# A change to a kernel

A Trainium2 kernel in Tile. Each change is traced through the code before it is run; then its result is given, and at the end why.

## The kernel

This version passes the check below. Parts that the changes do not touch are left out, as marked.

~~~python
from contextlib import ExitStack
import concourse.bass as bass
import concourse.tile as tile
from concourse import mybir
from concourse.bass import ts
from concourse.masks import make_identity
from concourse._compat import with_exitstack
F32 = mybir.dt.float32
AF = mybir.ActivationFunctionType
ALU = mybir.AluOpType
AX = mybir.AxisListType
PSUM = bass.MemoryType.PSUM
DRAM = bass.MemoryType.DRAM
P = 128
T = 512
NB = T // P
EPS = 1e-5
NORM_MIN = 1e-12
TOP_K = 6
BIG = 1610612736.0
I32 = mybir.dt.int32
PAD = -1.2345678e33
GONE = -3.0e38
def alive(gen):
    try:
        next(gen)
    except StopIteration:
        return False
    return True
def rounds(k):
    for _ in range(k):
        yield
def beside(gens, gap):
    gens, going, wait = list(gens), [], 0
    while gens or going:
        going = [g for g in going if alive(g)]
        if gens and wait <= 0:
            g = gens.pop(0)
            wait = gap
            if alive(g):
                going.append(g)
        wait -= 1
        if gens or going:
            yield
# ... lines 45 to 65 left out
):
    nc = tc.nc
    L, D = x.shape
    KD = D // P
    DI = w_dt_t.shape[0]
    M = DI // P
    G = M // 2
    NS = a_log.shape[1]
    TAPS = w_conv.shape[1]
    H = TAPS - 1
    SIZES = [T // 2] + [T] * (L // T - 1) + [T // 2]
    NC = len(SIZES)
    AT = [sum(SIZES[:c]) for c in range(NC)]
    E = router_t.shape[1]
    IS = sh_gate_t.shape[1]
    NSH = IS // P
    ID = D
    WT = D + 1
    RW = WT + E
    LANES = 3
    AHEAD = 2
    BANKS = 3
    SLOTS = (L - SIZES[-1]) * TOP_K // P + E - 1
    SLOTS += SLOTS % 2
    DUMMY = float(SLOTS * P)
    QC = -(-SLOTS // P)
    full = [max(0, (AT[c + 1] * TOP_K // P - (E - 1)) // 2 * 2) for c in range(NC - 1)]
    full[NC - 2] = SLOTS
    def blocks(c):
        return SIZES[c] // P
    const = ctx.enter_context(tc.tile_pool(name="const", bufs=1))
    stat = ctx.enter_context(tc.tile_pool(name="stat", bufs=1))
    q1 = ctx.enter_context(tc.tile_pool(name="q1", bufs=1))
    q2 = ctx.enter_context(tc.tile_pool(name="q2", bufs=2))
    dram = ctx.enter_context(tc.tile_pool(name="dram", bufs=2, space=DRAM))
    dr1 = ctx.enter_context(tc.tile_pool(name="dr1", bufs=1, space=DRAM))
    ps_m = ctx.enter_context(tc.tile_pool(name="ps_m", bufs=BANKS, space=PSUM))
    ctx.enter_context(tc.manual_schedule())
    held = [0]
    def room():
        while held[0] >= BANKS:
            yield
    def bank(name):
        held[0] += 1
        return ps_m.tile([P, T], F32, tag="mm", name=name)
    def free():
        held[0] -= 1
    threads = []
    def step():
        threads[:] = [g for g in threads if alive(g)]
    def drain(*gens):
        while any(g in threads for g in gens):
            step()
    ident = const.tile([P, P], F32, tag="ident", name="ident")
    make_identity(nc, ident)
    def normalize(rows, name):
        n = len(rows)
        mv = stat.tile([P, 16, 2], F32, tag="mv", name=f"mv_{name}", bufs=2)[:, :n]
        for b, row in enumerate(rows):
            st = stat.tile([P, 6], F32, tag="bn", name=f"bn_{name}_{b}", bufs=2)
            nc.vector.bn_stats(st, row)
            nc.vector.bn_aggr(mv[:, b, :], st)
        rstd = stat.tile([P, 16], F32, tag="rstd", name=f"rstd_{name}", bufs=2)[:, :n]
        nc.vector.tensor_scalar_add(rstd, mv[:, :, 1], EPS)
        yield
        nc.scalar.activation(rstd, rstd, AF.Sqrt)
        yield
        nc.vector.reciprocal(rstd, rstd)
        shift = stat.tile([P, 16], F32, tag="shift", name=f"shift_{name}", bufs=2)[:, :n]
        nc.vector.scalar_tensor_tensor(
            shift, mv[:, :, 0], -1.0, rstd, ALU.mult, ALU.mult
        )
        yield
        for b, row in enumerate(rows):
            nc.scalar.activation(
                row, row, AF.Identity, bias=shift[:, b : b + 1], scale=rstd[:, b : b + 1]
            )
    def load_expert_constants():
        nc.sync.dma_start(rw, router_t.rearrange("(k p) e -> p k e", p=P))
        nc.sync.dma_start(sbias, score_bias.partition_broadcast(P))
        nc.sync.dma_start(sg_w, sh_gate_t.rearrange("(k p) i -> p k i", p=P))
        nc.sync.dma_start(su_w, sh_up_t.rearrange("(k p) i -> p k i", p=P))
        nc.sync.dma_start(sd_w, sh_down_t.rearrange("(k p) d -> p k d", p=P))
        nc.vector.tensor_scalar_mul(sd_w, sd_w, 0.5)
    rw = const.tile([P, KD, E], F32, tag="rw", name="rw")
    sbias = const.tile([P, E], F32, tag="sbias", name="sbias")
    sg_w = const.tile([P, KD, IS], F32, tag="sg_w", name="sg_w")
    su_w = const.tile([P, KD, IS], F32, tag="su_w", name="su_w")
    sd_w = const.tile([P, NSH, D], F32, tag="sd_w", name="sd_w")
    ones = const.tile([P, P], F32, tag="ones", name="ones")
    nc.vector.memset(ones, 1.0)
    upto = const.tile([P, P], F32, tag="upto", name="upto")
# ... lines 158 to 161 left out
    rows_i = const.tile([P, L // P + 1], I32, tag="rows_i", name="rows_i")
    nc.gpsimd.iota(rows_i, pattern=[[P, L // P + 1]], base=0, channel_multiplier=1)
    place_i = const.tile([P, QC], I32, tag="place_i", name="place_i")
    nc.gpsimd.iota(place_i, pattern=[[P * P, QC]], base=0, channel_multiplier=P)
    place = const.tile([P, QC], F32, tag="place", name="place")
    nc.vector.tensor_copy(place, place_i)
    expert_i = const.tile([P, E], I32, tag="expert_i", name="expert_i")
    nc.gpsimd.iota(expert_i, pattern=[[1, E]], base=0, channel_multiplier=0)
    expert_no = const.tile([P, E], F32, tag="expert_no", name="expert_no")
    nc.vector.tensor_copy(expert_no, expert_i)
    rows_f = const.tile([P, L // P + 1], F32, tag="rows_f", name="rows_f")
    nc.vector.tensor_copy(rows_f, rows_i)
    blank = const.tile([P, RW], F32, tag="blank", name="blank")
    nc.vector.memset(blank, 0.0)
    nc.vector.tensor_copy(blank[:, ID : ID + 1], rows_f[:, L // P : L // P + 1])
    run = const.tile([P, E], F32, tag="run", name="run")
    given = const.tile([P, E], F32, tag="given", name="given")
    done = const.tile([P, E], F32, tag="done", name="done")
    opened = const.tile([P, E], F32, tag="opened", name="opened")
    total = const.tile([P, 2], F32, tag="total", name="total")
    lst = const.tile([P, 2, QC], F32, tag="lst", name="lst")
    for t in (run, given, done, opened, total, lst):
        nc.vector.memset(t, 0.0)
    xs = dr1.tile([(SLOTS + 1) * P, RW], F32, tag="xs", name="xs")
    acc = [dr1.tile([L + P, D], F32, tag=f"acc{i}", name=f"acc_{i}") for i in range(LANES)]
    def bound(c):
        return AT[c + 1] * TOP_K // P + E - 1 if c < NC - 2 else SLOTS + 1
    cleared_for = []
    def blanked(lo, hi, c):
        for j in range(lo, hi, 4):
            k = min(j + 4, hi)
            i = nc.sync.dma_start(
                xs[j * P : k * P, :].rearrange("(j p) f -> p j f", p=P),
                blank.unsqueeze(1).to_broadcast([P, k - j, RW]),
            )
            for v in puts + reads:
                tc.declare_no_dep(i.ins, v, reason="tiles not begun")
            cleared_for.append((c, i.ins))
            yield
    def cleared():
        for i in range(LANES):
            for lo in range(0 if i else L, L + P, T):
                hi = min(lo + T, L + P)
                nc.sync.dma_start(
                    acc[i][lo:hi, :].rearrange("(j p) f -> p j f", p=P),
                    blank[:, :D].unsqueeze(1).to_broadcast([P, (hi - lo) // P, D]),
                )
                yield
    row_of, x1T_of, hms_of, puts_of = {}, {}, {}, {}
    z_done, copied, turned_out = set(), set(), set()
    puts, reads, adds = [], [], []
    def prepare(c):
        nb, Tc = blocks(c), SIZES[c]
        row = row_of[c]
        x1T = q1.tile([P, KD, T], F32, tag="x1T", name=f"x1T_{c}")
        prob = stat.tile([P, NB, E], F32, tag="prob", name=f"prob_{c}")[:, :nb]
        mask = stat.tile([P, NB, E], F32, tag="mask", name=f"mask_{c}")[:, :nb]
        hms = []
        x1T_of[c], hms_of[c] = x1T, hms
        def turned(k):
            yield from room()
            pt = bank(f"pt_{c}_{k}")
            for b in range(nb):
                nc.tensor.transpose(pt[:, ts(b, P)], row[:, b, ts(k, P)], ident)
            yield
            nc.scalar.copy(x1T[:, k, :Tc], pt[:, :Tc])
            free()
        yield from beside([turned(k) for k in range(KD)], 1)
# ... lines 230 to 244 left out
        mx = stat.tile([P, NB], F32, tag="mx", name=f"mx_{c}")[:, :nb]
# ... lines 246 to 251 left out
        sm = stat.tile([P, NB], F32, tag="sm", name=f"sm_{c}")[:, :nb]
# ... lines 253 to 255 left out
        score = stat.tile([P, NB, E + 2], F32, tag="score", name=f"score_{c}")[:, :nb]
        left = stat.tile([P, NB, E + 2], F32, tag="left", name=f"left_{c}")[:, :nb]
        top = stat.tile([P, NB, 8], F32, tag="top", name=f"top_{c}")[:, :nb]
# ... lines 259 to 270 left out
        sm = stat.tile([P, NB], F32, tag="psm", name=f"psm_{c}")[:, :nb]
# ... lines 272 to 274 left out
        nc.vector.tensor_mul(
            row[:, :nb, WT:RW], prob, sm.unsqueeze(2).to_broadcast([P, nb, E])
        )
        if c < NC - 1:
            yield from ranked(c, mask)
        def shared(i):
            yield from room()
            pg = bank(f"spg_{c}_{i}")
            for k in range(KD):
                nc.tensor.matmul(
                    pg[:, :Tc], sg_w[:, k, ts(i, P)], x1T[:, k, :Tc],
                    start=(k == 0), stop=(k == KD - 1),
                )
            yield
            gt = q1.tile([P, T], F32, tag="sg", name=f"sg_{c}_{i}")[:, :Tc]
            nc.scalar.activation(gt, pg[:, :Tc], AF.Tanh, scale=0.5)
            yield
            hm = q2.tile([P, T], F32, tag="shm", name=f"shm_{c}_{i}")[:, :Tc]
            nc.vector.scalar_tensor_tensor(hm, gt, 1.0, pg[:, :Tc], ALU.add, ALU.mult)
            free()
            yield from room()
            pu = bank(f"spu_{c}_{i}")
            for k in range(KD):
                nc.tensor.matmul(
                    pu[:, :Tc], su_w[:, k, ts(i, P)], x1T[:, k, :Tc],
                    start=(k == 0), stop=(k == KD - 1),
                )
            yield
            yield
            nc.vector.tensor_mul(hm, hm, pu[:, :Tc])
            free()
            hms.append(hm)
        for i in range(NSH):
            yield from shared(i)
        if c == NC - 1:
            return
        for h in range(nb // 2):
            yield
            yield from room()
            po = bank(f"spo_{c}_{h}").rearrange("p (b d) -> p b d", d=D)
            for b in range(2):
# ... lines 316 to 322 left out
            base = q1.tile([P, 2, D], F32, tag="base", name=f"base_{c}_{h}")
# ... lines 324 to 332 left out
    def ranked(c, mask):
        nb = blocks(c)
        at = stat.tile([P, NB, 8], I32, tag="at", name=f"at_{c}")[:, :nb]
        def sm_tile(what, shape=None):
            return stat.tile(shape or [P, E], F32, tag=what, name=f"{what}_{c}")
        before = sm_tile("before", [P, NB, E])[:, :nb]
# ... lines 339 to 356 left out
        up, down = sm_tile("up"), sm_tile("down")
        half = (P - 1) / 2.0
        nc.vector.tensor_scalar(up, pc, half, BIG, ALU.add, ALU.add)
        nc.vector.tensor_scalar_add(up, up, -BIG)
        if c < NC - 2:
            nc.vector.tensor_scalar(down, pc, -half, BIG, ALU.add, ALU.add)
            nc.vector.tensor_scalar_add(down, down, -BIG)
        else:
            nc.vector.tensor_copy(down, up)
        new, end, start = sm_tile("new"), sm_tile("end"), sm_tile("start")
# ... lines 367 to 378 left out
        def wide(t):
            return t.unsqueeze(1).to_broadcast([P, nb, E])
# ... lines 381 to 392 left out
        part, fin = sm_tile("part"), sm_tile("fin")
# ... lines 394 to 400 left out
        base, first = sm_tile("base_e"), sm_tile("first")
# ... lines 402 to 419 left out
        def wide_q(t):
            return t.unsqueeze(1).to_broadcast([P, QC, E])
# ... lines 422 to 428 left out
        li = stat.tile([P, 2, QC], I32, tag="li", name=f"li_{c}")
# ... lines 430 to 442 left out
        order = dram.tile([2, QC * P], I32, tag="order", name=f"order_{c}")
# ... lines 444 to 446 left out
    def copies(c, at):
        row, n = row_of[c], 0
        for b in range(blocks(c)):
            for k in range(TOP_K):
# ... lines 451 to 454 left out
                i = nc.gpsimd.indirect_dma_start(
                    out=xs,
                    out_offset=bass.IndirectOffsetOnAxis(ap=at[:, b, k : k + 1], axis=0),
                    in_=row[:, b, :],
                    in_offset=None,
                )
# ... lines 461 to 471 left out
    def behind_puts(ins, c):
# ... lines 473 to 479 left out
        for name in puts_of[c]:
            tc.add_manual_dep(
# ... lines 482 to 485 left out
    def loaded(c, j, weights):
# ... lines 487 to 500 left out
        xt = q2.tile([P, 2, D + 1], F32, tag="xt", name=f"xt_{j}", bufs=3)
        wt = q2.tile([P, 2], F32, tag="wt", name=f"wt_{j}", bufs=8)
        gu, dn = [], []
        for i in range(2):
# ... lines 505 to 515 left out
            t = weights.tile([P, KD, 2 * P], F32, tag="gu", name=f"gu_{j + i}", bufs=6)
# ... lines 517 to 520 left out
            t = weights.tile([P, D], F32, tag="dn", name=f"dn_{j + i}", bufs=8)
            nc.sync.dma_start(t, down_t[bass.ds(e, 1), :, :].rearrange("o p d -> p (o d)"))
            dn.append(t)
        return xt, wt, gu, dn
    def turned_rows(j, xt):
        yield from room()
        pt = bank(f"pt_{j}")
        pt4 = pt.rearrange("p (i k t) -> p i k t", i=2, k=KD)
        for i in range(2):
            for k in range(KD):
                nc.tensor.transpose(pt4[:, i, k, :], xt[:, i, ts(k, P)], ident)
        yield
        xT = q2.tile([P, 2, KD, P], F32, tag="xsT", name=f"xsT_{j}")
        nc.scalar.copy(xT.rearrange("p i k t -> p (i k t)"), pt)
        free()
        no = q2.tile([P, 2], I32, tag="no", name=f"no_{j}", bufs=8)
        nc.scalar.copy(no, xt[:, :, D])
        turned_out.add(j)
        yield
        return xT, no
    def added(j, po, wt, no):
        yt = q2.tile([P, 2, D], F32, tag="yt", name=f"yt_{j}")
        for i in range(2):
            nc.scalar.mul(yt[:, i, :], po[:, i, :], wt[:, i : i + 1])
        free()
        yield
        for i in range(2):
            yield
            a = nc.gpsimd.indirect_dma_start(
                out=acc[(j + i) % LANES],
                out_offset=bass.IndirectOffsetOnAxis(ap=no[:, i : i + 1], axis=0),
                in_=yt[:, i, :],
                in_offset=None,
                compute_op=ALU.add,
            )
            adds.append(a.ins)
    def pair(j, xt, wt, gu, dn):
        xT, no = yield from turned_rows(j, xt)
        yield from room()
        pg = bank(f"pg_{j}").rearrange("p (h i t) -> p h i t", h=2, i=2)
        for h in range(2):
            for i in range(2):
                for k in range(KD):
                    nc.tensor.matmul(
                        pg[:, h, i, :], gu[i][:, k, ts(h, P)], xT[:, i, k, :],
                        start=(k == 0), stop=(k == KD - 1),
                    )
        yield
        gt = q2.tile([P, 2, P], F32, tag="gt", name=f"gt_{j}")
        nc.scalar.activation(gt, pg[:, 0, :, :], AF.Tanh, scale=0.5)
        yield
        hm = q2.tile([P, 2, P], F32, tag="hm", name=f"hm_{j}")
        nc.vector.scalar_tensor_tensor(gt, gt, 1.0, pg[:, 0, :, :], ALU.add, ALU.mult)
        nc.vector.tensor_mul(hm, gt, pg[:, 1, :, :])
        free()
        yield
        yield from room()
        po = bank(f"po_{j}").rearrange("p (i d) -> p i d", i=2)
        for i in range(2):
            nc.tensor.matmul(po[:, i, :], hm[:, i, :], dn[i], start=True, stop=True)
        yield
        yield from added(j, po, wt, no)
    def tiles(c, gap, js, weights, one):
        while c not in copied:
            yield
        if c == NC - 2:
            yield from rounds(4)
        st, going = {}, []
        for i in range(len(js) + AHEAD if js else 0):
            while i > 2 and i < len(js) and js[i - 3] not in turned_out:
                yield
            if i < len(js):
                st[i] = loaded(c, js[i], weights)
            k = i - AHEAD
            if 0 <= k < len(js):
                g = one(js[k], *st.pop(k))
                going.append(g)
                threads.append(g)
            yield from rounds(gap)
        while any(g in threads for g in going):
            yield
    def stage(c):
        return list(range(full[c - 1] if c else 0, full[c], 2))
    EARLY = 8
    with ExitStack() as c1:
        wp = c1.enter_context(tc.tile_pool(name="w1", bufs=1))
        p1 = c1.enter_context(tc.tile_pool(name="p1", bufs=1))
        p2 = c1.enter_context(tc.tile_pool(name="p2", bufs=2))
        p3 = c1.enter_context(tc.tile_pool(name="p3", bufs=3))
        qw = c1.enter_context(tc.tile_pool(name="qw", bufs=6))
        ps_y = c1.enter_context(tc.tile_pool(name="ps_y", bufs=1, space=PSUM))
        ps_a = c1.enter_context(tc.tile_pool(name="ps_a", bufs=3, space=PSUM))
        x_in = {}
        def load_x(c):
            t = p1.tile([P, NB, D], F32, tag="x", name=f"x_{c}")[:, : blocks(c)]
            nc.sync.dma_start(
                t, x[AT[c] : AT[c] + SIZES[c], :].rearrange("(b p) d -> p b d", p=P)
            )
            x_in[c] = t
        wcv = wp.tile([P, M, TAPS], F32, tag="wcv", name="wcv")
        nc.scalar.dma_start(wcv, w_conv.rearrange("(m p) k -> p m k", p=P))
        load_x(0)
        w_in = wp.tile([P, KD, 2 * DI], F32, tag="w_in", name="w_in")
        w_in_v = w_in_t.rearrange("(k p) o -> p k o", p=P)
        nc.sync.dma_start(w_in[:, :, :DI], w_in_v[:, :, :DI])
        bcv = wp.tile([P, M], F32, tag="bcv", name="bcv")
        bdt = wp.tile([P, M], F32, tag="bdt", name="bdt")
# ... lines 628 to 630 left out
        aneg = wp.tile([P, M, NS], F32, tag="aneg", name="aneg")
        nc.scalar.dma_start(aneg, a_log.rearrange("(m p) n -> p m n", p=P))
        w_bc = wp.tile([P, M, 2 * NS], F32, tag="w_bc", name="w_bc")
        nc.sync.dma_start(w_bc, w_bc_t.rearrange("(k p) o -> p k o", p=P))
        w_dt = wp.tile([P, M, DI], F32, tag="w_dt", name="w_dt")
        nc.sync.dma_start(w_dt, w_dt_t.rearrange("(k p) o -> p k o", p=P))
        nc.sync.dma_start(w_in[:, :, DI:], w_in_v[:, :, DI:])
        w_out = wp.tile([P, M, D], F32, tag="w_out", name="w_out")
        nc.sync.dma_start(w_out, w_out_t.rearrange("(k p) o -> p k o", p=P))
        taps = wp.tile([P, M, TAPS, P], F32, tag="taps", name="taps")
# ... lines 641 to 643 left out
        xin = wp.tile([P, M, H + T], F32, tag="xin", name="xin")
        nc.vector.memset(xin[:, :, :H], 0.0)
        hlast = wp.tile([P, NS, M], F32, tag="hlast", name="hlast")
# ... lines 647 to 650 left out
        def front(c, gap):
            nb, Tc = blocks(c), SIZES[c]
            xT = p2.tile([P, KD, T], F32, tag="xT", name=f"xT_{c}")
            xT_of[c] = xT
            def turned(k):
                yield from room()
                pt = bank(f"pxt_{c}_{k}")
                for b in range(nb):
                    nc.tensor.transpose(pt[:, ts(b, P)], x_in[c][:, b, ts(k, P)], ident)
                yield
                nc.scalar.copy(xT[:, k, :Tc], pt[:, :Tc])
                free()
# ... lines 663 to 669 left out
            u = p2.tile([P, M, T], F32, tag="u", name=f"u_{c}")[:, :, :Tc]
# ... lines 671 to 710 left out
            bc = p2.tile([2 * NS, T], F32, tag="bc", name=f"bc_{c}", bufs=1)[:, :Tc]
            nc.scalar.copy(bc, pb[: 2 * NS, :])
            free()
            dt = p2.tile([P, M, T], F32, tag="dt", name=f"dt_{c}")[:, :, :Tc]
            e = p1.tile([P, M, T], F32, tag="e", name=f"e_{c}")[:, :, :Tc]
            dt_of[c] = dt
            def stepped(m):
# ... lines 718 to 730 left out
                w = q1.tile([P, T], F32, tag="sg", name=f"w_{c}_{m}")[:, :Tc]
# ... lines 732 to 738 left out
            bcd = dram.tile([2 * NS, T], F32, tag="bcd", name=f"bcd_{c}")[:, :Tc]
# ... lines 740 to 749 left out
        def gate(c):
            while c - 1 not in z_done and c:
                yield
            z = p1.tile([P, NB, DI], F32, tag="z", name=f"z_{c}")[:, : blocks(c)]
            z_of[c] = z
            def projected(b):
                yield from room()
                pz = bank(f"pz_{c}_{b}")
                for k in range(KD):
                    nc.tensor.matmul(
                        pz, xT_of[c][:, k, ts(b, P)], w_in[:, k, DI:],
                        start=(k == 0), stop=(k == KD - 1),
                    )
                yield
                nc.scalar.copy(z[:, b, :], pz)
                free()
            yield from beside([projected(b) for b in range(blocks(c))], 2)
        def last_gate():
            yield from gate(NC - 1)
            yield
            nc.scalar.activation(z_of[NC - 1], z_of[NC - 1], AF.Silu)
            gated.add(NC - 1)
        def tail(c):
            nb = blocks(c)
            row = q1.tile([P, NB, RW], F32, tag="row", name=f"row_{c}")
            row_of[c] = row
            nc.sync.dma_start(
                row[:, :nb, :D],
                x[AT[c] : AT[c] + SIZES[c], :].rearrange("(b p) d -> p b d", p=P),
            )
            while (c, G - 1) not in multiplied:
                yield
            z = z_of[c]
            def turned(b, gts):
                yield from room()
                pg = bank(f"pgt_{c}_{b}")
                for k in range(M):
                    nc.tensor.transpose(pg[:, ts(k, P)], z[:, b, ts(k, P)], ident)
                yield
                gt = q2.tile([P, T], F32, tag="shm", name=f"gyt_{c}_{b}")
                nc.scalar.copy(gt, pg)
                free()
                gts[b] = gt
            for h in range(nb // 2):
                gts = {}
                yield from beside([turned(b, gts) for b in (2 * h, 2 * h + 1)], 1)
                yield
                yield from room()
                po = bank(f"px1_{c}_{h}").rearrange("p (b d) -> p b d", d=D)
                for b in range(2):
                    for k in range(M):
                        nc.tensor.matmul(
                            po[:, b, :], gts[2 * h + b][:, ts(k, P)], w_out[:, k, :],
                            start=(k == 0), stop=(k == M - 1),
                        )
                if h == nb // 2 - 1:
                    z_done.add(c)
                yield
                yield
                part = row[:, 2 * h : 2 * h + 2, :D]
                nc.vector.tensor_add(part, po, part)
                free()
            yield from normalize([row[:, b, :D] for b in range(nb)], f"a{c}")
            yield
            yield from prepare(c)
# ... lines 815 to 818 left out
        PER = G * NS * 2
        def load_bc(s, which):
            if s >= len(units) // 2:
                return
            c, g, n, _ = units[2 * s]
            t = p3.tile(
                [P, T], F32, tag="bc"[which] + "b", name=f"{'bc'[which]}b_{c}_{g}_{n}"
            )[:, : SIZES[c]]
            nc.sync.dma_start(
                t, bcd_of[c][2 * n + which : 2 * n + which + 1, :].partition_broadcast(P)
            )
            (c_of if which else b_of)[s] = t
        def du_at(q):
            if q >= len(units):
                return
            c, g, n, i = units[q]
            du = p3.tile([P, T], F32, tag="du", name=f"du_{q}", bufs=6)[:, : SIZES[c]]
            nc.gpsimd.tensor_mul(du, u_of[c][:, 2 * g + i, :], b_of[q // 2])
            du_of[q] = du
        def exp_at(q):
            if q >= len(units):
                return
            c, g, n, i = units[q]
            m = 2 * g + i
            h = ps_a.tile([P, T], F32, tag="h", name=f"h_{q}")[:, : SIZES[c]]
            nc.scalar.activation(
                h, dt_of[c][:, m, :], AF.Exp, scale=aneg[:, m, n : n + 1]
            )
            h_of[q] = h
        def keep(q):
            c, g, n, i = units[q]
            if c + 1 < NC:
                m = 2 * g + i
                nc.scalar.copy(hlast[:, n, m : m + 1], h_of[q][:, SIZES[c] - 1 : SIZES[c]])
        pending, multiplied = [], set()
        def summed(q):
            c, g, n, i = units[q]
            nb = blocks(c)
            if n == 0 and i == 0:
                y_of[c, g] = [
                    ps_y.tile([P, 2, DI // G], F32, tag=f"y{h}", name=f"y_{c}_{g}_{h}")
                    for h in range(nb // 2)
                ]
            hc = hc_of.pop(q)
            for b in range(nb):
                nc.tensor.matmul(
                    y_of[c, g][b // 2][:, b % 2, ts(i, P)], hc[:, ts(b, P)], ident,
                    start=(n == 0 and i == 0 and b % 2 == 0),
                    stop=(n == NS - 1 and i == 1 and b % 2 == 1),
                    is_transpose=True,
                )
        def multiply(c, g):
            assert c in gated
            for h, y in enumerate(y_of.pop((c, g))):
                part = z_of[c][:, 2 * h : 2 * h + 2, ts(g, DI // G)]
                nc.vector.tensor_mul(part, y, part)
            multiplied.add((c, g))
        pt = bank("warm")
        for _ in range(8):
# ... lines 878 to 880 left out
        first = front(0, 1)
        blanks = blanked(0, bound(0), 0)
        threads.append(first)
        while first in threads:
# ... lines 885 to 900 left out
        for q, (c, g, n, i) in enumerate(units):
            if q % PER == 0:
# ... lines 903 to 909 left out
                if c + 1 < NC:
                    mains.append(front(c + 1, 3))
                else:
                    mains.append(last_gate())
                if 0 < c < NC - 1:
                    ahead = blanked(bound(c - 1), bound(c), c)
                if 2 <= c:
                    late = tiles(c - 2, 4, stage(c - 2), qw, pair)
                    threads.append(late)
                if c == NC - 1:
                    early = tiles(NC - 2, 3, stage(NC - 2)[:EARLY], qw, pair)
                    threads.append(early)
                threads.extend(mains)
            if q % 4 == 0 and 0 < c < NC - 1:
                alive(ahead)
# ... lines 925 to 937 left out
            hc = p3.tile([P, T], F32, tag="hc", name=f"hc_{q}", bufs=6)[:, : SIZES[c]]
# ... lines 939 to 949 left out
            step()
            if q % PER == PER - 6:
                drain(*mains)
            if q % PER == PER - 1 and 0 < c < NC - 1:
                assert not alive(ahead)
        while pending:
            summed(pending.pop(0))
        step()
        multiply(NC - 1, G - 1)
        last_tail = tail(NC - 1)
        threads.append(last_tail)
        drain(last_tail, late, early)
    fw = ctx.enter_context(tc.tile_pool(name="fw", bufs=1))
    f2 = ctx.enter_context(tc.tile_pool(name="f2", bufs=2))
    f3 = ctx.enter_context(tc.tile_pool(name="f3", bufs=3))
    ps_o = ctx.enter_context(tc.tile_pool(name="ps_o", bufs=1, space=PSUM))
    ps_g = ctx.enter_context(tc.tile_pool(name="ps_g", bufs=3, space=PSUM))
    EG = 4
    last = NC - 1
    nb, Tc = blocks(last), SIZES[last]
    row, x1T, hms = row_of[last], x1T_of[last], hms_of[last]
    sums = [ps_o.tile([P, T], F32, tag=f"o{b}", name=f"o_{b}")[:, :D] for b in range(nb)]
    GU = KD * 2 * P
    wall = fw.tile([P, E, GU + D], F32, tag="wall", name="wall")
    def pair_of(j, xt, wt, es, _):
        xT, no = yield from turned_rows(j, xt)
        yield from room()
        pg = bank(f"pg_{j}").rearrange("p (i h t) -> p i h t", h=2, i=2)
        for i in range(2):
            for k in range(KD):
                w = wall[:, bass.ds(es[i], 1), ts(k, 2 * P)].rearrange("p o i -> p (o i)")
                nc.tensor.matmul(
                    pg[:, i].rearrange("p h t -> p (h t)"), xT[:, i, k, :], w,
                    start=(k == 0), stop=(k == KD - 1),
                )
        yield
        gt = f3.tile([P, 2, P], F32, tag="gtr", name=f"gt_{j}")
        nc.scalar.activation(gt, pg[:, :, 0, :], AF.Tanh, scale=0.5)
        yield
        nc.vector.scalar_tensor_tensor(gt, gt, 1.0, pg[:, :, 0, :], ALU.add, ALU.mult)
        nc.vector.tensor_mul(gt, gt, pg[:, :, 1, :])
        free()
        yield
        yield from room()
        pt = bank(f"pht_{j}")
        for i in range(2):
            nc.tensor.transpose(pt[:, ts(i, P)], gt[:, i, :], ident)
        yield
        hT = f3.tile([P, 2, P], F32, tag="hT", name=f"hT_{j}")
        nc.scalar.copy(hT.rearrange("p i t -> p (i t)"), pt[:, : 2 * P])
        free()
        yield
        yield from room()
        po = bank(f"po_{j}").rearrange("p (i d) -> p i d", i=2)
        for i in range(2):
            w = wall[:, bass.ds(es[i], 1), GU:].rearrange("p o i -> p (o i)")
            nc.tensor.matmul(po[:, i, :], hT[:, i, :], w, start=True, stop=True)
        yield
        yield from added(j, po, wt, no)
    columns, through = {}, []
    def weights():
        yield from room()
        pw = bank("pw")
        for b in range(nb):
            nc.tensor.transpose(pw[:E, ts(b, P)], row[:, b, WT:RW], ident)
        yield
        ct = f2.tile([E, T], F32, tag="ct", name="ct", bufs=1)[:, :Tc]
        nc.scalar.copy(ct, pw[:E, :Tc])
        free()
        yield
        cd = dram.tile([E, T], F32, tag="cd", name="cd", bufs=1)[:, :Tc]
        nc.sync.dma_start(cd, ct)
        yield
        for e in range(0, E, EG):
            while e >= 3 * EG and e - 2 * EG - 1 not in done_with:
                yield
            cb = f2.tile([P, EG, T // 2], F32, tag="cb", name=f"cb_{e}", bufs=3)
            nc.sync.dma_start(cb, cd[e : e + EG, :].partition_broadcast(P))
            for i in range(EG):
                columns[e + i] = cb[:, i, :]
            yield
    def second(hm, w, first, final):
        for b in range(nb):
            nc.tensor.matmul(sums[b], hm[:, ts(b, P)], w, start=first, stop=final)
    def expert(e):
        while e not in columns:
            yield
        yield from room()
        pg = ps_g.tile([P, T], F32, tag="g", name=f"pg_all_{e}")[:, :Tc]
        pu = bank(f"pu_all_{e}")[:, :Tc]
        for h, p in enumerate((pg, pu)):
            for k in range(KD):
                nc.tensor.matmul(
                    p, wall[:, e, (2 * k + h) * P : (2 * k + h + 1) * P], x1T[:, k, :Tc],
                    start=(k == 0), stop=(k == KD - 1),
                )
        yield
        g = f3.tile([P, Tc], F32, tag="g", name=f"g_all_{e}")
        nc.scalar.activation(g, pg, AF.Tanh, scale=0.5)
        yield
        nc.vector.scalar_tensor_tensor(g, g, 1.0, pg, ALU.add, ALU.mult)
        nc.vector.tensor_mul(g, g, columns[e])
        hm = f3.tile([P, Tc], F32, tag="hm", name=f"hm_all_{e}")
        nc.vector.tensor_mul(hm, g, pu)
        free()
        done_with.add(e)
        yield
        through.append(e)
        second(hm, wall[:, e, GU:], False, len(through) == E)
    def walls():
        for e in range(E):
            nc.sync.dma_start(
                wall[:, e, :GU].rearrange("p (k i) -> p k i", k=KD),
                gate_up_t[e].rearrange("(k p) i -> p k i", p=P),
            )
            nc.sync.dma_start(wall[:, e, GU:], down_t[e])
            if e % 2:
                yield
        stored.append(True)
    def dense():
        for i in range(NSH):
            second(hms[i], sd_w[:, i, :], i == 0, False)
        for e in range(E):
            g = expert(e)
            threads.append(g)
            yield from rounds(2)
            while HALF <= e + 1 and rest in threads:
                yield
        while g in threads:
            yield
        yield
        o = f2.tile([P, nb, D], F32, tag="last", name="out_last", bufs=1)
        for b in range(nb):
            nc.vector.tensor_add(o[:, b, :], sums[b], row[:, b, :D])
        yield from normalize([o[:, b, :] for b in range(nb)], f"f{last}")
        yield
        nc.sync.dma_start(
            out[AT[last] :, :].rearrange("(b p) d -> p b d", p=P), o
        )
    def finish(cs):
        while rest in threads:
            yield
        loads = []
        for c in cs:
            t = [
                f2.tile([P, NB, D], F32, tag=f"out{i}", name=f"out_{c}_{i}")
                for i in range(LANES)
            ]
            for i in range(LANES):
                nc.sync.dma_start(
                    t[i][:, : blocks(c)],
                    acc[i][AT[c] : AT[c] + SIZES[c], :].rearrange("(b p) d -> p b d", p=P),
                )
            loads.append(t)
            yield
        rows = []
        for c, t in zip(cs, loads):
            yield
            a = t[0][:, : blocks(c)]
            for b in t[1:]:
                nc.vector.tensor_add(a, a, b[:, : blocks(c)])
            rows += [a[:, b, :] for b in range(blocks(c))]
        yield from normalize(rows, f"f{cs[0]}")
        yield
        for c, t in zip(cs, loads):
            nc.sync.dma_start(
                out[AT[c] : AT[c] + SIZES[c], :].rearrange("(b p) d -> p b d", p=P),
                t[0][:, : blocks(c)],
            )
    def finishes():
        for lo in range(0, last, 2):
            yield from finish(list(range(lo, min(lo + 2, last))))
    def last_tiles():
        while not stored:
            yield
        yield from tiles(NC - 2, 3, stage(NC - 2)[EARLY:], None, pair_of)
    stored, done_with = [], set()
    HALF = 14
    rest = last_tiles()
    threads += [walls(), weights(), dense(), rest, finishes()]
    while threads:
        step()
def kernel(**inputs):
    import numpy as np
    import concourse.bacc as _bacc
    import concourse.tile as _tile
    from concourse import mybir as _mybir
    from concourse.bass_utils import run_bass_kernel_spmd as _run
    a = {k: np.asarray(v) for k, v in inputs.items()}
    x = a["L0_attn_x"]
    w_bc = np.stack([a["L0_attn_W_B"], a["L0_attn_W_C"]], axis=1)
    w_bc = w_bc.reshape(-1, w_bc.shape[-1])
    ins = {
        "x": x.reshape(-1, x.shape[-1]),
        "w_in_t": a["L0_attn_W_in"].T,
        "w_conv": a["L0_attn_W_conv"][:, 0, :],
        "b_conv": a["L0_attn_b_conv"],
        "w_dt_t": a["L0_attn_W_dt"].T,
        "b_dt": a["L0_attn_b_dt"],
        "w_bc_t": w_bc.T,
        "a_log": a["L0_attn_A_log"],
        "w_out_t": a["L0_attn_W_out"].T,
        "router_t": a["L0_ffn_router_weight"].T,
        "score_bias": a["L0_ffn_e_score_bias"],
        "gate_up_t": a["L0_ffn_gate_up_proj"].transpose(0, 2, 1),
        "down_t": a["L0_ffn_down_proj"].transpose(0, 2, 1),
        "sh_gate_t": a["L0_ffn_shared_gate_w"].T,
        "sh_up_t": a["L0_ffn_shared_up_w"].T,
        "sh_down_t": a["L0_ffn_shared_down_w"].T,
    }
    nc = _bacc.Bacc("TRN2", target_bir_lowering=False, num_devices=1)
    arrays, args = {}, []
    for name, v in ins.items():
        v = np.ascontiguousarray(v)
        arrays[f"in_{name}_dram"] = v
        args.append(
            nc.dram_tensor(
                f"in_{name}_dram", v.shape, _mybir.dt.from_np(v.dtype), kind="ExternalInput"
            ).ap()
        )
    shape = ins["x"].shape
    args.append(
        nc.dram_tensor(
            "out_0_dram", shape, _mybir.dt.from_np(np.dtype("float32")), kind="ExternalOutput"
        ).ap()
    )
    with _tile.TileContext(nc) as tc:
        kernel_body(tc, *args)
    r = _run(nc, [arrays], core_ids=[0])
    return r.results[0]["out_0_dram"].reshape(x.shape)
~~~

## The check

Each version is built for the chip and then run in the instruction-level simulator with its race detector on. The run must end, and the outputs must be finite and agree with the reference within bounds. A version can fail by a data race, a semaphore race, a deadlock, NaN or inf, wrong values, a read of memory that it has not written, or a refusal by the build. The simulator fills memory that was never written with NaN and refuses most reads of bytes that still belong to an earlier tile. Tile gives a tile its slot at its first write; tiles of one tag take their slots in the order in which the code first writes them, while other ready work may be reordered; a deadlock over slots is found when the kernel is built.

## Change 1, to the kernel above

~~~diff
--- before.py
+++ after.py
@@ -75,22 +75,23 @@
     H = TAPS - 1
     SIZES = [T // 2] + [T] * (L // T - 1) + [T // 2]
     NC = len(SIZES)
-    AT = [sum(SIZES[:c]) for c in range(NC)]
+    AT = [sum(SIZES[:c]) for c in range(NC + 1)]
     E = router_t.shape[1]
     IS = sh_gate_t.shape[1]
     NSH = IS // P
     ID = D
     WT = D + 1
     RW = WT + E
-    LANES = 3
+    LANES = 4
     AHEAD = 2
     BANKS = 3
-    SLOTS = (L - SIZES[-1]) * TOP_K // P + E - 1
+    MORE = 5
+    SLOTS = L * TOP_K // P + E - 1
     SLOTS += SLOTS % 2
     DUMMY = float(SLOTS * P)
     QC = -(-SLOTS // P)
-    full = [max(0, (AT[c + 1] * TOP_K // P - (E - 1)) // 2 * 2) for c in range(NC - 1)]
-    full[NC - 2] = SLOTS
+    full = [max(0, (AT[c + 1] * TOP_K // P - (E - 1)) // 2 * 2) for c in range(NC)]
+    full[NC - 1] = SLOTS
     def blocks(c):
         return SIZES[c] // P
     const = ctx.enter_context(tc.tile_pool(name="const", bufs=1))
@@ -101,15 +102,24 @@
     dr1 = ctx.enter_context(tc.tile_pool(name="dr1", bufs=1, space=DRAM))
     ps_m = ctx.enter_context(tc.tile_pool(name="ps_m", bufs=BANKS, space=PSUM))
     ctx.enter_context(tc.manual_schedule())
-    held = [0]
+    held, turn = [0], [0]
+    pools = [ps_m] * BANKS
     def room():
-        while held[0] >= BANKS:
+        while held[0] >= len(pools):
             yield
     def bank(name):
         held[0] += 1
-        return ps_m.tile([P, T], F32, tag="mm", name=name)
+        turn[0] += 1
+        return pools[turn[0] % len(pools)].tile([P, T], F32, tag="mm", name=name)
     def free():
         held[0] -= 1
+    live = {}
+    def take(tag, n):
+        while live.get(tag, 0) >= n:
+            yield
+        live[tag] = live.get(tag, 0) + 1
+    def give(tag):
+        live[tag] -= 1
     threads = []
     def step():
         threads[:] = [g for g in threads if alive(g)]
@@ -182,10 +192,11 @@
     lst = const.tile([P, 2, QC], F32, tag="lst", name="lst")
     for t in (run, given, done, opened, total, lst):
         nc.vector.memset(t, 0.0)
+    between = const.tile([P, 1], F32, tag="between", name="between")
     xs = dr1.tile([(SLOTS + 1) * P, RW], F32, tag="xs", name="xs")
     acc = [dr1.tile([L + P, D], F32, tag=f"acc{i}", name=f"acc_{i}") for i in range(LANES)]
     def bound(c):
-        return AT[c + 1] * TOP_K // P + E - 1 if c < NC - 2 else SLOTS + 1
+        return AT[c + 1] * TOP_K // P + E - 1 if c < NC - 1 else SLOTS + 1
     cleared_for = []
     def blanked(lo, hi, c):
         for j in range(lo, hi, 4):
@@ -275,8 +286,7 @@
         nc.vector.tensor_mul(
             row[:, :nb, WT:RW], prob, sm.unsqueeze(2).to_broadcast([P, nb, E])
         )
-        if c < NC - 1:
-            yield from ranked(c, mask)
+        yield from ranked(c, mask)
         def shared(i):
             yield from room()
             pg = bank(f"spg_{c}_{i}")
@@ -306,8 +316,6 @@
             hms.append(hm)
         for i in range(NSH):
             yield from shared(i)
-        if c == NC - 1:
-            return
         for h in range(nb // 2):
             yield
             yield from room()
@@ -358,7 +366,7 @@
         half = (P - 1) / 2.0
         nc.vector.tensor_scalar(up, pc, half, BIG, ALU.add, ALU.add)
         nc.vector.tensor_scalar_add(up, up, -BIG)
-        if c < NC - 2:
+        if c < NC - 1:
             nc.vector.tensor_scalar(down, pc, -half, BIG, ALU.add, ALU.add)
             nc.vector.tensor_scalar_add(down, down, -BIG)
         else:
@@ -452,6 +460,8 @@
                 n += 1
                 if n % 3 == 0:
                     yield
+                if c == NC - 1:
+                    nc.gpsimd.memset(between, 0.0)
                 i = nc.gpsimd.indirect_dma_start(
                     out=xs,
                     out_offset=bass.IndirectOffsetOnAxis(ap=at[:, b, k : k + 1], axis=0),
@@ -523,6 +533,7 @@
             dn.append(t)
         return xt, wt, gu, dn
     def turned_rows(j, xt):
+        yield from take("xsT", 2)
         yield from room()
         pt = bank(f"pt_{j}")
         pt4 = pt.rearrange("p (i k t) -> p i k t", i=2, k=KD)
@@ -538,7 +549,8 @@
         turned_out.add(j)
         yield
         return xT, no
-    def added(j, po, wt, no):
+    def added(j, po, wt, no, lane):
+        yield from take("yt", 2)
         yt = q2.tile([P, 2, D], F32, tag="yt", name=f"yt_{j}")
         for i in range(2):
             nc.scalar.mul(yt[:, i, :], po[:, i, :], wt[:, i : i + 1])
@@ -547,13 +559,14 @@
         for i in range(2):
             yield
             a = nc.gpsimd.indirect_dma_start(
-                out=acc[(j + i) % LANES],
+                out=acc[lane + (j + i) % 2],
                 out_offset=bass.IndirectOffsetOnAxis(ap=no[:, i : i + 1], axis=0),
                 in_=yt[:, i, :],
                 in_offset=None,
                 compute_op=ALU.add,
             )
             adds.append(a.ins)
+        give("yt")
     def pair(j, xt, wt, gu, dn):
         xT, no = yield from turned_rows(j, xt)
         yield from room()
@@ -565,6 +578,8 @@
                         pg[:, h, i, :], gu[i][:, k, ts(h, P)], xT[:, i, k, :],
                         start=(k == 0), stop=(k == KD - 1),
                     )
+        give("xsT")
+        yield from take("hm", 2)
         yield
         gt = q2.tile([P, 2, P], F32, tag="gt", name=f"gt_{j}")
         nc.scalar.activation(gt, pg[:, 0, :, :], AF.Tanh, scale=0.5)
@@ -578,15 +593,19 @@
         po = bank(f"po_{j}").rearrange("p (i d) -> p i d", i=2)
         for i in range(2):
             nc.tensor.matmul(po[:, i, :], hm[:, i, :], dn[i], start=True, stop=True)
-        yield
-        yield from added(j, po, wt, no)
+        give("hm")
+        give("dn")
+        yield
+        yield from added(j, po, wt, no, 0)
     def tiles(c, gap, js, weights, one):
         while c not in copied:
             yield
-        if c == NC - 2:
+        if c >= NC - 2:
             yield from rounds(4)
         st, going = {}, []
         for i in range(len(js) + AHEAD if js else 0):
+            if i < len(js) and weights is not None:
+                yield from take("dn", 4)
             while i > 2 and i < len(js) and js[i - 3] not in turned_out:
                 yield
             if i < len(js):
@@ -601,13 +620,12 @@
             yield
     def stage(c):
         return list(range(full[c - 1] if c else 0, full[c], 2))
-    EARLY = 8
+    qw = ctx.enter_context(tc.tile_pool(name="qw", bufs=6))
     with ExitStack() as c1:
         wp = c1.enter_context(tc.tile_pool(name="w1", bufs=1))
         p1 = c1.enter_context(tc.tile_pool(name="p1", bufs=1))
         p2 = c1.enter_context(tc.tile_pool(name="p2", bufs=2))
         p3 = c1.enter_context(tc.tile_pool(name="p3", bufs=3))
-        qw = c1.enter_context(tc.tile_pool(name="qw", bufs=6))
         ps_y = c1.enter_context(tc.tile_pool(name="ps_y", bufs=1, space=PSUM))
         ps_a = c1.enter_context(tc.tile_pool(name="ps_a", bufs=3, space=PSUM))
         x_in = {}
@@ -911,16 +929,16 @@
                     mains.append(front(c + 1, 3))
                 else:
                     mains.append(last_gate())
-                if 0 < c < NC - 1:
+                if 0 < c:
                     ahead = blanked(bound(c - 1), bound(c), c)
                 if 2 <= c:
                     late = tiles(c - 2, 4, stage(c - 2), qw, pair)
                     threads.append(late)
                 if c == NC - 1:
-                    early = tiles(NC - 2, 3, stage(NC - 2)[:EARLY], qw, pair)
+                    early = tiles(NC - 2, 3, stage(NC - 2), qw, pair)
                     threads.append(early)
                 threads.extend(mains)
-            if q % 4 == 0 and 0 < c < NC - 1:
+            if q % 4 == 0 and 0 < c:
                 alive(ahead)
             if i == 0:
                 load_bc(q // 2 + 2, 1)
@@ -950,7 +968,7 @@
             step()
             if q % PER == PER - 6:
                 drain(*mains)
-            if q % PER == PER - 1 and 0 < c < NC - 1:
+            if q % PER == PER - 1 and 0 < c:
                 assert not alive(ahead)
         while pending:
             summed(pending.pop(0))
@@ -958,19 +976,14 @@
         multiply(NC - 1, G - 1)
         last_tail = tail(NC - 1)
         threads.append(last_tail)
-        drain(last_tail, late, early)
+        while NC - 1 not in z_done or late in threads:
+            step()
     fw = ctx.enter_context(tc.tile_pool(name="fw", bufs=1))
-    f2 = ctx.enter_context(tc.tile_pool(name="f2", bufs=2))
     f3 = ctx.enter_context(tc.tile_pool(name="f3", bufs=3))
-    ps_o = ctx.enter_context(tc.tile_pool(name="ps_o", bufs=1, space=PSUM))
-    ps_g = ctx.enter_context(tc.tile_pool(name="ps_g", bufs=3, space=PSUM))
-    EG = 4
-    last = NC - 1
-    nb, Tc = blocks(last), SIZES[last]
-    row, x1T, hms = row_of[last], x1T_of[last], hms_of[last]
-    sums = [ps_o.tile([P, T], F32, tag=f"o{b}", name=f"o_{b}")[:, :D] for b in range(nb)]
+    pools += [ctx.enter_context(tc.tile_pool(name="ps_n", bufs=MORE, space=PSUM))] * MORE
     GU = KD * 2 * P
     wall = fw.tile([P, E, GU + D], F32, tag="wall", name="wall")
+    sums = fw.tile([P, L // P, D], F32, tag="sums", name="sums")
     def pair_of(j, xt, wt, es, _):
         xT, no = yield from turned_rows(j, xt)
         yield from room()
@@ -982,6 +995,7 @@
                     pg[:, i].rearrange("p h t -> p (h t)"), xT[:, i, k, :], w,
                     start=(k == 0), stop=(k == KD - 1),
                 )
+        give("xsT")
         yield
         gt = f3.tile([P, 2, P], F32, tag="gtr", name=f"gt_{j}")
         nc.scalar.activation(gt, pg[:, :, 0, :], AF.Tanh, scale=0.5)
@@ -1005,57 +1019,7 @@
             w = wall[:, bass.ds(es[i], 1), GU:].rearrange("p o i -> p (o i)")
             nc.tensor.matmul(po[:, i, :], hT[:, i, :], w, start=True, stop=True)
         yield
-        yield from added(j, po, wt, no)
-    columns, through = {}, []
-    def weights():
-        yield from room()
-        pw = bank("pw")
-        for b in range(nb):
-            nc.tensor.transpose(pw[:E, ts(b, P)], row[:, b, WT:RW], ident)
-        yield
-        ct = f2.tile([E, T], F32, tag="ct", name="ct", bufs=1)[:, :Tc]
-        nc.scalar.copy(ct, pw[:E, :Tc])
-        free()
-        yield
-        cd = dram.tile([E, T], F32, tag="cd", name="cd", bufs=1)[:, :Tc]
-        nc.sync.dma_start(cd, ct)
-        yield
-        for e in range(0, E, EG):
-            while e >= 3 * EG and e - 2 * EG - 1 not in done_with:
-                yield
-            cb = f2.tile([P, EG, T // 2], F32, tag="cb", name=f"cb_{e}", bufs=3)
-            nc.sync.dma_start(cb, cd[e : e + EG, :].partition_broadcast(P))
-            for i in range(EG):
-                columns[e + i] = cb[:, i, :]
-            yield
-    def second(hm, w, first, final):
-        for b in range(nb):
-            nc.tensor.matmul(sums[b], hm[:, ts(b, P)], w, start=first, stop=final)
-    def expert(e):
-        while e not in columns:
-            yield
-        yield from room()
-        pg = ps_g.tile([P, T], F32, tag="g", name=f"pg_all_{e}")[:, :Tc]
-        pu = bank(f"pu_all_{e}")[:, :Tc]
-        for h, p in enumerate((pg, pu)):
-            for k in range(KD):
-                nc.tensor.matmul(
-                    p, wall[:, e, (2 * k + h) * P : (2 * k + h + 1) * P], x1T[:, k, :Tc],
-                    start=(k == 0), stop=(k == KD - 1),
-                )
-        yield
-        g = f3.tile([P, Tc], F32, tag="g", name=f"g_all_{e}")
-        nc.scalar.activation(g, pg, AF.Tanh, scale=0.5)
-        yield
-        nc.vector.scalar_tensor_tensor(g, g, 1.0, pg, ALU.add, ALU.mult)
-        nc.vector.tensor_mul(g, g, columns[e])
-        hm = f3.tile([P, Tc], F32, tag="hm", name=f"hm_all_{e}")
-        nc.vector.tensor_mul(hm, g, pu)
-        free()
-        done_with.add(e)
-        yield
-        through.append(e)
-        second(hm, wall[:, e, GU:], False, len(through) == E)
+        yield from added(j, po, wt, no, 2)
     def walls():
         for e in range(E):
             nc.sync.dma_start(
@@ -1066,67 +1030,41 @@
             if e % 2:
                 yield
         stored.append(True)
-    def dense():
-        for i in range(NSH):
-            second(hms[i], sd_w[:, i, :], i == 0, False)
-        for e in range(E):
-            g = expert(e)
-            threads.append(g)
-            yield from rounds(2)
-            while HALF <= e + 1 and rest in threads:
-                yield
-        while g in threads:
-            yield
-        yield
-        o = f2.tile([P, nb, D], F32, tag="last", name="out_last", bufs=1)
-        for b in range(nb):
-            nc.vector.tensor_add(o[:, b, :], sums[b], row[:, b, :D])
-        yield from normalize([o[:, b, :] for b in range(nb)], f"f{last}")
-        yield
-        nc.sync.dma_start(
-            out[AT[last] :, :].rearrange("(b p) d -> p b d", p=P), o
-        )
-    def finish(cs):
-        while rest in threads:
-            yield
-        loads = []
-        for c in cs:
-            t = [
-                f2.tile([P, NB, D], F32, tag=f"out{i}", name=f"out_{c}_{i}")
-                for i in range(LANES)
-            ]
-            for i in range(LANES):
-                nc.sync.dma_start(
-                    t[i][:, : blocks(c)],
-                    acc[i][AT[c] : AT[c] + SIZES[c], :].rearrange("(b p) d -> p b d", p=P),
-                )
-            loads.append(t)
-            yield
-        rows = []
-        for c, t in zip(cs, loads):
-            yield
-            a = t[0][:, : blocks(c)]
-            for b in t[1:]:
-                nc.vector.tensor_add(a, a, b[:, : blocks(c)])
-            rows += [a[:, b, :] for b in range(blocks(c))]
-        yield from normalize(rows, f"f{cs[0]}")
-        yield
-        for c, t in zip(cs, loads):
-            nc.sync.dma_start(
-                out[AT[c] : AT[c] + SIZES[c], :].rearrange("(b p) d -> p b d", p=P),
-                t[0][:, : blocks(c)],
-            )
+    FEW, MANY = 2, 4
+    def rows_of(t, b, n):
+        return t[b * P : (b + n) * P, :].rearrange("(b p) d -> p b d", p=P)
+    def halfway():
+        while early in threads or last_tail in threads:
+            yield
+        for b in range(0, L // P, FEW):
+            other = qw.tile([P, FEW, D], F32, tag="gu", name=f"other_{b}")
+            nc.sync.dma_start(sums[:, b : b + FEW, :], rows_of(acc[0], b, FEW))
+            nc.sync.dma_start(other, rows_of(acc[1], b, FEW))
+            yield from rounds(6)
+            nc.vector.tensor_add(sums[:, b : b + FEW, :], sums[:, b : b + FEW, :], other)
+    def finish(b):
+        part = wall[:, b : b + MANY, :].rearrange("p e i -> p (e i)")
+        part = part[:, : 2 * MANY * D].rearrange("p (l b d) -> p l b d", l=2, d=D)
+        for i in range(2):
+            nc.sync.dma_start(part[:, i], rows_of(acc[2 + i], b, MANY))
+        yield
+        whole = sums[:, b : b + MANY, :]
+        for i in range(2):
+            nc.vector.tensor_add(whole, whole, part[:, i])
+        yield from normalize([sums[:, b + i, :] for i in range(MANY)], f"f{b}")
+        yield
+        nc.sync.dma_start(rows_of(out, b, MANY), whole)
     def finishes():
-        for lo in range(0, last, 2):
-            yield from finish(list(range(lo, min(lo + 2, last))))
+        while rest in threads or half in threads:
+            yield
+        yield from beside([finish(b) for b in range(0, L // P, MANY)], 1)
     def last_tiles():
         while not stored:
             yield
-        yield from tiles(NC - 2, 3, stage(NC - 2)[EARLY:], None, pair_of)
-    stored, done_with = [], set()
-    HALF = 14
-    rest = last_tiles()
-    threads += [walls(), weights(), dense(), rest, finishes()]
+        yield from tiles(NC - 1, 3, stage(NC - 1), None, pair_of)
+    stored = []
+    rest, half = last_tiles(), halfway()
+    threads += [walls(), rest, half, finishes()]
     while threads:
         step()
 def kernel(**inputs):
~~~

### Trace

1. The hunks in order.
 - Sizes: `AT` gains an entry; `LANES` goes 3 to 4; `SLOTS`, `full` and `bound` cover all L rows.
 - `bank` rotates over `pools`; `take`/`give` count tags `xsT`, `hm`, `dn`, `yt`.
 - `between`: a [P, 1] tile, memset on GpSimd before the last chunk's scatters.
 - `prepare`/`ranked` run their routing and `base` parts for the last chunk too.
 - `added` takes a `lane`; `pair` and `pair_of` give slots back; `tiles` takes `dn`.
 - `qw` moves outside `c1`; `early` covers the whole stage; the drain becomes a `z_done` loop.
 - `ps_o`, `ps_g`, `f2` and the dense path go; `ps_n` (5 banks), `sums`, `halfway` and a new `finish` come.

2. Shapes. `pt.rearrange("p (i k t) -> p i k t", i=2, k=KD)` on 512 columns gives KD = 2 and D = 256. `pz` written from `w_in[:, k, DI:]` gives DI = 512, so M = 4 and G = 2. L, E and NS are not printed. `full` indexes `AT[c + 1]` for c = NC - 1, so entry NC is needed; `range(NC + 1)` supplies it.

3. PSUM total. Inside `c1`: `ps_m` 3, `ps_a` 3, `ps_y` tags y0 and y1 with one buffer, together 8. Afterwards `ps_m` 3 plus `ps_n` 5 is 8. Tile [P, 512] F32 is exactly one 2 KiB bank. It fits the 8 banks that the Trainium skill's PSUM page gives.

4. Does anything still use `c1` memory after it closes? The loop ends when `NC - 1` is in `z_done` and `late` is gone. `z_done.add(c)` stands after the last `w_out` matmuls and after the last `z` transposes were emitted. What remains of `last_tail` uses `row` (q1), `stat`, `po` (`ps_m`), `x1T` (q1) and `shm` (q2). `early` uses `qw`, now from `ctx`, and q2. Closed by `qw = ctx.enter_context(...)` before `with ExitStack() as c1`.

5. Lanes. `pair` passes lane 0, so adds go to acc 0 and 1; `pair_of` passes 2, so acc 2 and 3. j is even, so i = 0 hits the even lane and i = 1 the odd one. Accumulates to one lane follow each other; the Trainium skill's DMA page warns that an accumulate beside another access of the same bytes can lose data. Tile tracks these DRAM tiles and makes the later one wait. `cleared` loops `range(LANES)`, so acc 3 is zeroed; acc 0 rows below L come from `base`, which the last chunk now also reaches because its `return` is gone.

6. Do early tiles touch rows of the last chunk's base? `stage(NC-2)` ends at `full[NC-2]`, rounded down after subtracting E - 1, so those tiles are filled by earlier chunks. `halfway` reads acc 0 and 1 only after `early` and `last_tail` left `threads`, when all their writes are in the code. This closes. `ranked`, `copies`, `behind_puts` and `loaded` are partly left out; their orderings cannot be read here.

7. `between`: a GpSimd memset to SBUF, legal, written only, same engine each time. The scatter after it neither reads nor writes it.

8. Banks in Python. `room` counts all of `pools`. In phase one a pair holds `pg` while waiting for `hm`, and holds `hm` while waiting for a bank for `po`. A jam needs two `hm` holders plus three `pg` holders, five pairs. `take("dn", 4)` admits four until `give("dn")`, so at most two banks are stuck and the third circulates. A `po` waits for `yt`, whose holders need no bank. Closed by the `dn` count.

9. Can the `dn` count itself jam? A tile is loaded at i and its pair starts at i + 2, so one `tiles` thread keeps two loaded and unstarted. Alone: i = 0 and 1 take two, i = 2 takes a third and starts pair 0; two more run; it moves. With `late` and `early` together, two unstarted each make four, and neither could take a fifth: an endless `step()`. It needs `early` to take two while `late` still has tiles to load.

10. Timing of that. `late` starts at the head of chunk NC - 1, and loads about one tile in four rounds; a T chunk gives 512 * 6 / 128 = 24 slots, 12 pairs, about 48 rounds. `early` waits for NC - 2 in `copied`, which follows `tail(NC-2)`: two halves of transposes and matmuls, `normalize`, `prepare`, `ranked`, then 24 scatters with a yield before each and one more at every third, then `rounds(4)`. That is also about 50 rounds. Once `late` has i at or above `len(js)` it takes no more and releases its pairs. The overlap looks narrow, but left-out yields prevent an exact count. It stays a possible hang.

11. Banks in phase three. `turn % 8` sends three turns to `ps_m` and five to `ps_n`, so `held < 8` does not promise a free slot in the chosen pool. Holds last one or two rounds: `pt` one, `pg` two, `po` one while `yt` is free. `yt` lasts three rounds, and pairs start every three. The third-last turn on `ps_m` is eight turns back, normally freed. Right after the pools grow, up to three old banks sit in `ps_m`; their readers follow within two rounds.

12. `xt` has 3 buffers while `early` and `rest` may overlap. Each starts a pair two loads later, about six rounds; `turned_out` throttles each thread. A blocked load waits for a transpose whose own load came before it. No cycle shows at equal gaps.

13. `finish`. Generators start one round apart. Round 3: generator 0 emits reciprocal and shift, generator 1 its Sqrt, generator 2 its first `rstd` write, which needs generator 0's slot (bufs = 2). That slot is released by generator 0's Identity activations in round 4. They need only `shift` and `rstd` already emitted on VectorE ahead of the blocked write; the Sqrt ahead of them on ScalarE needs `rstd` of generator 1, also earlier. No cycle. `mv` of generator 0 is last read earlier in round 3.

14. `part` is carved from `wall[:, b : b + 4, :]`: 4 * 768 = 3072 values, 2048 used. Its DMA is emitted after `rest` finished, and Tile orders it behind the matmul reads. It needs L/P no larger than E; neither is printed. `other` under tag `gu` is 2 * 256, the size of a `gu` tile.

15. SBUF afterwards. `f2` and most of `f3` go, `sums` (1 KiB per 128 rows) and `qw` (6 * 2 KiB + 8 * 1 KiB) come; inside `c1` `qw` was there already. Growth is small.

16. Weighing. Nothing fails on every schedule. The foremost risk is the `dn` count shared by `late` and `early` (D), next the two PSUM pools at the changeover. The riskiest new access is the wall reused as scratch, closed by `while rest in threads or half in threads`. The forecast is a pass with moderate confidence.

Verdict before the run: it passes the check (chance of passing: 60 in 100).

### Result

The version passed the check.

## Why change 1 passed

A near version produced NaN or inf:

~~~text
NonfiniteError: xs_118 has 32896 nan elements, 100%
~~~

From that version to this one:

~~~diff
--- before.py
+++ after.py
@@ -930,5 +930,5 @@
                 else:
                     mains.append(last_gate())
-                if 0 < c < NC - 1:
+                if 0 < c:
                     ahead = blanked(bound(c - 1), bound(c), c)
                 if 2 <= c:
@@ -939,5 +939,5 @@
                     threads.append(early)
                 threads.extend(mains)
-            if q % 4 == 0 and 0 < c < NC - 1:
+            if q % 4 == 0 and 0 < c:
                 alive(ahead)
             if i == 0:
@@ -969,5 +969,5 @@
             if q % PER == PER - 6:
                 drain(*mains)
-            if q % PER == PER - 1 and 0 < c < NC - 1:
+            if q % PER == PER - 1 and 0 < c:
                 assert not alive(ahead)
         while pending:
~~~

`SLOTS = L * TOP_K // P + E - 1` now holds the last chunk's rows, and `stage(NC - 1)` runs up to `full[NC - 1] = SLOTS`. A slot that routing fills only partly, or the dummy slot that it never fills, is still loaded. The code therefore needs `blanked` to write it first: zeros, plus a spare row number at or above L in column `ID`.

For c = NC - 2, `bound` stops at `AT[NC - 1] * TOP_K // P + E - 1`. From there to `SLOTS + 1` lie 12 slots for the last 256 rows, one dummy, and one more if rounding adds it: 13 or 14. With `if 0 < c:`, chunk NC - 1 makes `blanked(bound(c - 1), bound(c), c)`, four DMAs at most. `alive(ahead)` issues them, and `assert not alive(ahead)` demands that they are all issued before `last_tail`, whose scatters may fill those slots, is created.

The near version kept `0 < c < NC - 1` at all three places, so nothing blanked that range. Its message counts 32896 = 128 * 257 NaN elements, the size of one [128, D + 1] load from `xs`. That is likely a slot no scatter reached; the message does not name the slot or its reader, and `loaded` is partly left out. The rule comes from the code and the checker: never-written memory holds NaN.

On a chip. No chip run of this version is shown, and a pass in the simulator leaves that open.

The trace in hindsight. One statement in step 15 is false: of the four tags in `f3` only `g` and `hm` go, while `gtr` and `hT` stay, so half of `f3` goes and not most; the forecast did not rest on it. The pass rested mainly on steps 8 to 14, which weigh banks, slots and the `wall` scratch. The real near risk was missed: step 1 names `bound` but omits the three changed `ahead` guards, and no step asks who blanks the last 13 or 14 slots. The result settles the doubt of steps 9 and 10 for this build: `late` and `early` did not jam on the `dn` count. It also settles step 11's changeover and step 14's unprinted need that L/P not exceed E, as far as the simulator shows. Steps 6 and 10 rested partly on left-out lines of `ranked`, `copies` and `loaded`; step 10's round counts were estimates.

To carry over. When a change extends a padded scatter buffer to a further chunk, check that the blanking loop's guards, and not only its bounds, reach that chunk and finish before its scatters, because partly filled slots and the dummy slot are loaded too.
